# A change to a kernel

A Trainium2 kernel in raw Bass. Each change is traced through the code before it is run; then its result is given, and at the end why.

## The inputs

The reference program's inputs, by name, type and shape:

~~~text
x: float32 [8, 512, 256]
cond_256: float32 [8, 64]
L0_cond_Wd: float32 [128, 256]
L0_cond_bd: float32 [128]
L0_cond_Wu: float32 [256, 128]
L0_cond_bu: float32 [256]
L0_cond_Wdd: float32 [32768, 64]
L0_cond_bdd: float32 [32768]
L0_cond_Wdu: float32 [32768, 64]
L0_cond_bdu: float32 [32768]
L1_cond_norm_w: float32 [256, 64]
L1_cond_up_w: float32 [2048, 256]
L1_cond_down_w: float32 [256, 1024]
L2_cond_weight: float32 [256]
L2_cond_bias: float32 [256]
L2_cond_lin_w: float32 [256, 64]
L2_cond_lin_b: float32 [256]
L3_cond_attn_gamma_w: float32 [256, 64]
L3_cond_attn_beta_w: float32 [256, 64]
L3_cond_W_q: float32 [256, 256]
L3_cond_W_k: float32 [256, 256]
L3_cond_W_v: float32 [256, 256]
L3_cond_W_o: float32 [256, 256]
L3_cond_attn_alpha_w: float32 [256, 64]
L3_cond_ffn_gamma_w: float32 [256, 64]
L3_cond_ffn_beta_w: float32 [256, 64]
L3_cond_gate_w: float32 [1024, 256]
L3_cond_hidden_w: float32 [1024, 256]
L3_cond_out_w: float32 [256, 1024]
L3_cond_out_b: float32 [256]
L3_cond_ffn_alpha_w: float32 [256, 64]
~~~

## The kernel

This version passes the check below. Parts that the changes do not touch are left out, as marked.

~~~python
import numpy as np
import concourse.bass as bass
from concourse import mybir
from contextlib import ExitStack
F32 = mybir.dt.float32
F32R = mybir.dt.float32r
BF16 = mybir.dt.bfloat16
ALU = mybir.AluOpType
ACT = mybir.ActivationFunctionType
AX = mybir.AxisListType
P = 128
NB = 8
L = 512
D = 256
DC = D // P
TT = L // P
# ... lines 17 to 20 left out
NH = 16
DH = D // NH
DMA = 16
ROUND = 12582912.0
V_SCALE, V_AGAMMA, V_ABETA, V_FGAMMA, V_FBETA, NV = range(6)
# ... lines 26 to 38 left out
def column(cvec, v, c, b):
    o = (v * DC + c) * NB + b
# ... lines 41 to 51 left out
def build(nc, x, x_t, cond_block, cond_t, cond_w, wdd_t, wdu_t, base_w, bd, rows, down_t,
          pieces, eye, out, stop_after=9):
    with ExitStack() as whole:
# ... lines 55 to 63 left out
        k.bank = [whole.enter_context(nc.psum_tensor(f"bank{i}", [P, 512], F32))
                  for i in range(8)]
        k.passed = k.sem("passed")
        k.xres = sb("xres", [P, NB, TT * D], F32)
        k.ident = sb("ident", [P, P], F32)
        k.cvec = sb("cvec", [P, NV * DC * NB], F32)
        k.cond = sb("cond", [H, NB], F32)
# ... lines 71 to 73 left out
        with ExitStack() as mlp:
# ... lines 75 to 78 left out
            k.wdb = sb("wdb", [P, NB, DC * BN], F32, mlp)
            k.wub = sb("wub", [P, NB, D], F32, mlp)
# ... lines 81 to 84 left out
            k.b2 = sb("b2", [P, NB, D], F32, mlp)
# ... lines 86 to 102 left out
def prepare(k, stack):
# ... lines 104 to 119 left out
    scratch = nc.dram_tensor("delta_scratch", (2, 2, NB, NC, 4, 512), F32, kind="Internal").ap()
# ... lines 121 to 137 left out
    with nc.Block() as block:
# ... lines 139 to 174 left out
        def _(act):
            act.wait_ge(down_in, DMA)
            act.activation(junk, down, ACT.Abs, accum_out=small[:, 0:1]).then_inc(abs_ready, 1)
            for b in range(NB):
# ... lines 179 to 181 left out
            for c in range(2 * NC):
# ... lines 183 to 187 left out
                act.activation(delta[:, c % NC, :], bank[c % 4][:, :], ACT.Copy)\
                   .then_inc(delta_evac, 1)
                if c % (NC // 2) == NC // 2 - 1:
# ... lines 191 to 193 left out
                    for j in range(4):
                        for half in range(2):
                            r = 32 * j + NB * half
                            act.dma_start(scratch[m, half, :, slots, j, :],
                                          delta[r:r + NB, slots, :])\
# ... lines 199 to 205 left out
                if c in up_at:
                    n = up_at[c]
                    act.wait_ge(up_in[n], DMA)
                    act.activation(part(k.up_hi, n), whole[:, n % 2, :], ACT.Copy)\
# ... lines 210 to 215 left out
        def _(dve):
# ... lines 217 to 227 left out
            link(dve.tensor_scalar(down, down, ROUND, 1.0, ALU.subtract, ALU.min))
# ... lines 229 to 231 left out
            link(dve.tensor_copy(k.cvec[:, :],
                                 bank[4][:, 0:NV * DC * NB]))
            sc = k.cvec[:, V_SCALE * DC * NB:(V_SCALE + 1) * DC * NB]
            link(dve.tensor_scalar_add(sc, sc, 1.0))
            dve.wait_ge(consts_in, 7 * DMA)
            for b in range(NB):
# ... lines 238 to 240 left out
            w_b = row[:, R_WEIGHT, :].unsqueeze(1).to_broadcast([P, NB, D])
            b_b = row[:, R_BIAS, :].unsqueeze(1).to_broadcast([P, NB, D])
            link(dve.tensor_tensor(k.w2[:, :], row[:, R_WEIGHT, :], row[:, R_WEIGHT, :],
                                   ALU.mult))
            dve.wait_ge(tanh_ready, NB)
# ... lines 246 to 252 left out
            for n in range(UPS):
                dve.wait_ge(hi_ready, n + 1)
                if n == UPS - 1:
                    dve.wait_ge(raw_in[0], 2 * DMA)
                    link(dve.scalar_tensor_tensor(
                        k.wdb[:, :, :], k.wdb[:, :, :], 0.1,
                        base[:, 0, :].unsqueeze(1).to_broadcast([P, NB, D]), ALU.mult, ALU.add))
                dve.tensor_tensor(part(k.up_lo, n), whole[:, n % 2, :], part(k.up_hi, n),
                                  ALU.subtract).then_inc(lo_ready, 1)
        @block.tensor
        def _(pe):
# ... lines 264 to 268 left out
            for v in range(NV):
                for c in range(DC):
                    o = (v * DC + c) * NB
                    last = pe.matmul(bank[4][:, o:o + NB], cw[:, v, c * P:(c + 1) * P],
                                     k.cond[:, :], start=True, stop=True)
            last.then_inc(cvec_mm, 1)
            for b in range(NB):
# ... lines 276 to 292 left out
def adapter_and_mlp(k, stack):
# ... lines 294 to 298 left out
    full = sb("full", [P, DC, 2 * P], F32, stack)
    relu = full[:, :, :].rearrange("p c t -> p (c t)")
# ... lines 301 to 337 left out
    LAST = NB - 1
    HP = PC // 2
    assert NB == 2 * NG
# ... lines 341 to 344 left out
    with k.nc.Block() as block:
        @block.sync
        def _(sp):
# ... lines 348 to 366 left out
            with sp.Fori(1, LAST) as b:
# ... lines 368 to 371 left out
            load_weights(LAST)
        @block.tensor
        def _(pe):
# ... lines 375 to 433 left out
            def body(b, first, last, ahead=True):
                for t in range(TT):
                    up(b, t, 0)
                    if t == 1 and not last:
                        adapter_up(b + 1)
                    if not (first and t < 2):
                        down(*((b - 1, t + 2) if t < 2 else (b, t - 2)))
                    if t == 0 and not last:
                        adapter_down(b + 1)
                    up(b, t, 1)
                    if not (first and t == 0):
                        quant_transposes(*((b - 1, 3) if t == 0 else (b, t - 1)))
                    if not last:
                        if t >= 2:
                            norm_transposes(b + 1, t - 2)
# ... lines 449 to 454 left out
            with pe.Fori(1, LAST - 1) as b:
                body(b, False, False)
            body(LAST - 1, False, False, False)
            body(LAST, False, True, False)
            down(LAST, 2)
            quant_transposes(LAST, 3)
            down(LAST, 3)
        @block.scalar
        def _(act):
# ... lines 464 to 475 left out
            def scaled(b, half):
# ... lines 477 to 482 left out
                for c in range(DC):
                    act.activation(full[:, c, :], f[:, c * 2 * P:(c + 1) * 2 * P], ACT.Copy,
                                   scale=column(k.cvec, V_SCALE, c, b))\
# ... lines 486 to 492 left out
            def split_weights(b):
                act.wait_ge(w_in, (b + 1) * DMA)
                act.activation(half_piece(k.wt_hi, b), xt_flat, ACT.Copy).then_inc(wt_hi_ready, 1)
            def copy_quant(b, t):
                act.wait_ge(qt_mm, b * 4 + t + 1)
                wait(act, y_mm, b * 4 + t)
                act.activation(quant_t[:, :, :], qt_view, ACT.Copy).then_inc(qt_ready, 1)
            def body(b, first, last, ahead=True):
                scaled(b, 1)
                if first:
                    split_weights(0)
                for t in range(TT):
                    gelu_of(b, t, 0)
                    if t == 0 and not last:
                        relu_of(b + 1)
                    gelu_of(b, t, 1)
                    if not (first and t == 0):
                        copy_quant(*((b - 1, 3) if t == 0 else (b, t - 1)))
                    if not last:
                        if t == 1:
                            mean_squares(b + 1)
                            split_weights(b + 1)
                        if t == 2:
                            scaled(b + 1, 0)
# ... lines 517 to 520 left out
            with act.Fori(1, LAST - 1) as b:
                body(b, False, False)
            body(LAST - 1, False, False, False)
            body(LAST, False, True, False)
            copy_quant(LAST, 3)
        @block.vector
        def _(dve):
# ... lines 528 to 556 left out
            def split_h(b, half):
                dve.wait_ge(full_ready, b * 4 + 2 * half + 2)
                wait(dve, value_mm, b * 8 + 4 * half - 4)
                dve.tensor_copy(h_hi[:, :, half * 2 * P:(half + 1) * 2 * P], full[:, :, :])\
# ... lines 561 to 568 left out
            def quantise(b, t):
# ... lines 570 to 587 left out
                dve.tensor_scalar(quant[:, :], act_out[:, :], ROUND, 127.0,
                                  ALU.subtract, ALU.min).then_inc(quant_ready, 1)
# ... lines 590 to 603 left out
            def centre(b):
                dve.wait_ge(rstd_ready, b + 1)
                for t in range(TT):
                    part = pick(k.xres, b, slice(t * D, (t + 1) * D))
                    dve.tensor_scalar(part, part, mv[:, t, 0:1], rstd[:, t:t + 1], ALU.subtract,
                                      ALU.mult).then_inc(xc_ready, 1)
            def body(b, first, last, ahead=True):
                split_h(b, 1)
                if first:
                    split_inputs(1)
                for t in range(TT):
                    product(b, t, 0)
                    if t == 2 and not first:
                        centre(b - 1)
                    if not (first and t < 2):
                        add_mlp(*((b - 1, t + 2) if t < 2 else (b, t - 2)))
                    if t == 0 and not last:
                        split_relu(b + 1)
                    if t == 1 and not last:
                        add_adapter(b + 1)
                    product(b, t, 1)
                    quantise(b, t)
                    if not last:
                        if t == 1:
                            normalise(b + 1)
                        if t == 2:
                            split_h(b + 1, 0)
                            if ahead:
                                split_inputs(b + 2)
# ... lines 633 to 639 left out
            with dve.Fori(1, LAST - 1) as b:
                body(b, False, False)
            body(LAST - 1, False, False, False)
            body(LAST, False, True, False)
            add_mlp(LAST, 2)
            add_mlp(LAST, 3)
            centre(LAST)
        @block.gpsimd
        def _(pool):
            def lo(out, value, hi, sem):
                alone(pool, k.passed)
                pool.tensor_tensor(out, value, hi, ALU.subtract)\
# ... lines 652 to 682 left out
            def split_h(b, half):
                pool.wait_ge(hh_ready, b * 2 + half + 1)
                lo(h_lo[:, :, half * 2 * P:(half + 1) * 2 * P], full[:, :, :],
# ... lines 686 to 711 left out
            def body(b, first, last, ahead=True):
                split_h(b, 1)
                if first:
                    rest_weights(0)
                    split_inputs(1)
                if not last:
                    add_bias(b + 1)
                    split_relu(b + 1)
                if not first:
                    norm_scale(b - 1)
                if not last:
                    rms_of(b + 1)
                    rest_weights(b + 1)
                if not last:
                    split_h(b + 1, 0)
                if ahead:
                    split_inputs(b + 2)
                if not first:
                    condition(b - 1)
# ... lines 731 to 736 left out
            with pool.Fori(1, LAST - 1) as b:
                body(b, False, False)
            body(LAST - 1, False, False, False)
            body(LAST, False, True, False)
            norm_scale(LAST)
            condition(LAST)
def transformer(k, stack):
    nc, bank, sb = k.nc, k.bank, k.sb
    STEPS, QUADS = NH * TT, NH // 4
# ... lines 746 to 754 left out
    heads = sb("heads", [P, TT, D], F32, stack)
    split = sb("split", [P, 2, 2 * L], F32, stack)
    xn_a = split[:, 0].rearrange("p (t d) -> p t d", t=TT)
    full_a = split[:, 1].rearrange("p (c t) -> p c t", c=DC)
    act_t = [sb(f"exit_{n}", [P, DC, L], F32R, stack) for n in ("hi", "lo")]
# ... lines 760 to 777 left out
    scratch = nc.dram_tensor("qk_scratch", (NB, 2, 2, 2, P, L), F32, kind="Internal").ap()
    S, ST = bank[0:2], bank[2:4]
    PV, T, M = bank[4], bank[5], bank[6:8]
# ... lines 781 to 785 left out
    a_xt, a_full, a_hi, a_lo = s("a_xt"), s("a_full"), s("a_hi"), s("a_lo")
# ... lines 787 to 796 left out
    cond_ready, alpha_mm, alpha_ready = s("cond_ready"), s("alpha_mm"), s("alpha_ready")
    ab_ready, o_mm, o_hi, o_lo = s("ab_ready"), s("o_mm"), s("o_hi"), s("o_lo")
    wo_mm, wo_scaled, x4_ready = s("wo_mm"), s("wo_scaled"), s("x4_ready")
    c_ms, c_mse, c_rms, c_xn = s("c_ms"), s("c_mse"), s("c_rms"), s("c_xn")
    c_xt, c_full, c_hi, c_lo = s("c_xt"), s("c_full"), s("c_hi"), s("c_lo")
    x4b_ready = s("x4b_ready")
    gate_mm, hid_mm, tanh_ready, silu_ready = s("gate_mm"), s("hid_mm"), s("t_tanh"), s("silu")
    hid_ready, hid_hi, hid_lo = s("hid_ready"), s("hid_hi"), s("hid_lo")
    out_mm, out_scaled, x5_ready, stored = s("out_mm"), s("out_sc"), s("x5_ready"), s("stored")
    LAST = NB - 1
# ... lines 807 to 817 stand in the diff
        n = step + LEAD
        return (b + n // STEPS, n % STEPS // 16, n % 16)
    with nc.Block() as block:
        @block.sync
        def _(sp):
            def store_qk(b, n):
                sp.wait_ge(qk_hi, b * 4 + n + 1)
                sp.wait_ge(qk_lo, b * 4 + n + 1)
                dst = scratch[b:b + 1] if isinstance(b, int) else scratch[bass.ds(b, 1)]
                sp.dma_start(dst[:, n // 2, n % 2].rearrange("o h q t -> q (o h) t"),
                             split[:, n % 2].rearrange("q (h t) -> q h t", h=2))\
                  .then_inc(qk_out[n % 2], DMA)
            def load_stacks(b, g):
# ... lines 831 to 833 left out
                wait(sp, st_mm, (b - 1) * STEPS + 16 * g + 16)
                src = scratch[b:b + 1] if isinstance(b, int) else scratch[bass.ds(b, 1)]
                for which, dst, parts in ((0, stack_q, (0, 0, 1)), (1, stack_k, (0, 1, 0))):
                    for a in range(2):
                        for i, hl in enumerate(parts):
                            r = 64 * a + DH * i
                            rows = src[:, which, a, hl, 32 * g:32 * g + 32, :]
# ... lines 841 to 851 left out
            def store_out(b, half):
                sp.wait_ge(x5_ready, b * 2 + half + 1)
# ... lines 854 to 858 left out
            def body(b, entry, attend, leave, leave_before):
                if attend:
                    load_stacks(b, 3)
                if leave_before:
                    store_out(b - 2, 1)
                if attend:
                    store_max(b, 1)
                if entry:
                    for n in range(4):
                        store_qk(b + 1, n)
                    load_stacks(b + 1, 0)
                if attend:
                    store_max(b, 2)
                if entry:
                    load_stacks(b + 1, 1)
                if attend:
                    store_max(b, 3)
                if entry:
                    load_stacks(b + 1, 2)
                if leave:
                    store_out(b - 1, 0)
                if entry:
                    store_max(b + 1, 0)
# ... lines 882 to 892 left out
            with sp.Fori(2, LAST) as b:
                body(b, True, True, True, True)
            body(LAST, False, True, True, True)
            body(NB, False, False, True, True)
            store_out(LAST, 1)
            sp.wait_ge(stored, 2 * NB * DMA)
        @block.tensor
        def _(pe):
            last_use = {}
            def claim(which, taken_by, value):
                wait(pe, *last_use[which])
                last_use[which] = (taken_by, value)
            def transposes(out, src, c, done):
                for t in range(TT):
                    last = pe.transpose(out[:, t * P:(t + 1) * P], src[:, t, c * P:(c + 1) * P],
                                        k.ident[:, :])
# ... lines 909 to 916 stand in the diff
                claim(n % 2, qk_lo, b * 4 + n + 1)
                for c in range(DC):
                    o = n // 2 * 512 + c * 256 + n % 2 * P
                    last = matmul3(pe, M[n % 2][:, :], pair(W, o, P), [x[:, c, :] for x in h_t],
                                   c == 0, c == DC - 1)
                last.then_inc(qk_mm, 1)
            def token_major(out, left, t, o, done):
                for i in range(2):
                    for c in range(DC):
# ... lines 926 to 929 left out
            def project_v(b, i):
                claim(i, vn_ready, b * 2 + i + 1)
                token_major(M[i], h_t, 2 * i, 1024, v_mm)
            def scores(b, g, i):
                j, t = divmod(i, 4)
                n = b * STEPS + 16 * g + i
# ... lines 936 to 942 left out
            def max_transpose(b, g):
                pe.wait_ge(max_ready, b * STEPS + 16 * g + 16)
                claim("T", minus_ready, b * 4 + g + 1)
                pe.transpose(T[0:16, 0:P], maxes[:, g % 2, :], k.ident[:, :])\
                  .then_inc(max_mm, 1)
            def scores_t(b, g, i):
                t, j = divmod(i, 4)
                n = b * STEPS + 16 * g + i
# ... lines 951 to 957 left out
            def weigh_values(b, g, t):
                pe.wait_ge(exp_ready, b * STEPS + 16 * g + 4 * t + 4)
# ... lines 960 to 967 left out
            def head_transposes(b, g):
                pe.wait_ge(ht_ready, b * 4 + g + 1)
                claim("T", heads_ready, b * 4 + g + 1)
                for t in range(TT):
                    last = pe.transpose(T[:, t * P:(t + 1) * P], heads_t[:, t * P:(t + 1) * P],
                                        k.ident[:, :])
                last.then_inc(heads_mm, 1)
            def alpha_rows(b):
                pe.wait_ge(cond_ready, b + 1)
                claim("T", alpha_ready, b + 1)
                pe.matmul(T[:, :], cond_b[:, 0:1].to_broadcast([H, P]), alpha_w[:, :],
# ... lines 979 to 986 stand in the diff
                claim(i, wo_scaled, b * 2 + i + 1)
                token_major(M[i], act_t, 2 * i, 1536, wo_mm)
            def exit_transposes(b, c):
                pe.wait_ge(c_xn, b * 4 + 4)
                claim("T", c_full, b * 2 + c + 1)
                transposes(T, xn_c, c, c_xt)
            def mlp_in(b, half, i, which):
                n = b * 8 + half * 4 + i
                if i == 0 and half == 0:
                    pe.wait_ge(c_hi, b + 1)
                    pe.wait_ge(c_lo, b + 1)
                claim(which, (silu_ready, hid_ready)[which], n + 1)
                for e in range(2):
                    for c in range(DC):
                        o = c * FF + (2 * i + e) * P
                        last = matmul3(pe, M[which][:, e * 2 * P:(e + 1) * 2 * P],
                                       [w[:, G_GATE + which, o:o + P] for w in W],
                                       [x[:, c, half * 2 * P:(half + 1) * 2 * P] for x in act_t],
                                       c == 0, c == DC - 1)
                last.then_inc((gate_mm, hid_mm)[which], 1)
            def mlp_out(b, half, quarter):
                i, part = divmod(quarter, 2)
                if quarter == 0:
                    claim(1, out_scaled, b * 2 + half + 1)
                done = b * 8 + half * 4 + 2 * part + 2
                pe.wait_ge(hid_hi, done)
                pe.wait_ge(hid_lo, done)
                for m in range(4 * part, 4 * part + 4):
                    x = [y[:, m, i * P:(i + 1) * P] for y in hid]
                    last = matmul3(pe, M[1][:, i * D:(i + 1) * D], x,
                                   [w[:, G_OUT, m * D:(m + 1) * D] for w in W],
# ... lines 1018 to 1029 stand in the diff
                    g, i = divmod(step, 16)
                    if attend:
                        scores_t(b, g, i)
                        if entry or step + LEAD < STEPS:
                            scores(*ahead(b, step))
                    if i == 2 and (leave if g == 0 else attend):
                        weigh_values(*((b - 1, 3, 3) if g == 0 else (b, g - 1, 3)))
                    if attend and i in (6, 10, 14):
# ... lines 1038 to 1048 stand in the diff
                            exit_transposes(b - 1, EXIT_T.index(step))
                        name, half, n = unit(step)
                        if name in ("gate", "hidden"):
                            mlp_in(b - 1, half, n, int(name == "hidden"))
                        if name == "out":
                            mlp_out(b - 1, half, n)
                    if entry:
                        if step in ENTRY_T:
                            entry_transposes(b + 1, ENTRY_T.index(step))
                        if step in QK:
# ... lines 1059 to 1065 stand in the diff
            entry_transposes(0, 0)
            entry_transposes(0, 1)
            for n in range(4):
                project_qk(0, n)
            project_v(0, 0)
            project_v(0, 1)
            for n in range(LEAD):
# ... lines 1073 to 1084 stand in the diff
                ms, done, out = ((rms_a, a_ms, junk[:, :]), (rms_c, c_ms, xn_c[:, 0, :]))[which]
                if which == 1:
                    wait(act, hid_ready, b * 8)
                for t in range(TT):
                    if which == 1:
                        act.wait_ge(x4_ready, b * 2 + t // 2 + 1)
                    wait(act, done, b * 4 + t)
                    wait(act, (a_mse, c_mse)[which], b)
                    act.activation(out, pick(k.xres, b, slice(t * D, (t + 1) * D)),
                                   ACT.Square, accum_out=ms[:, 0, t:t + 1]).then_inc(done, 1)
            def modulate(b, c, which):
                if which == 0:
                    act.wait_ge(a_xt, b * 2 + c + 1)
                    wait(act, qk_out[1], b * 2 * DMA)
                    full, done, v = full_a, a_full, V_AGAMMA
                else:
                    act.wait_ge(c_xt, b * 2 + c + 1)
# ... lines 1102 to 1108 stand in the diff
                act.wait_ge(qk_mm, b * 4 + n + 1)
                wait(act, qk_out[n % 2], (b * 2 + n // 2) * DMA)
                act.activation(split[:, n % 2, 0:L].bitcast(F32R), M[n % 2][:, :], ACT.Copy)\
                   .then_inc(qk_hi, 1)
            def copy_v(b, i):
                act.wait_ge(v_mm, b * 2 + i + 1)
                wait(act, v_ready, b)
                act.activation(
                    v_next[:, 2 * i:2 * i + 2, 0:NH * VW]
                    .rearrange("p t (h c) -> p t h c", c=VW)[:, :, :, 0:DH],
                    M[i][:, :].rearrange("p (t h c) -> p t h c", t=2, c=DH), ACT.Copy)\
                   .then_inc(vn_ready, 1)
            def exp(b, g, i):
                t, j = divmod(i, 4)
                act.wait_ge(st_mm, b * STEPS + 16 * g + i + 1)
                if j == 0:
                    wait(act, pv_mm, b * 16 + g * 4 + t - 1)
                act.activation(probs[:, t % 2, j, :], ST[i % 2][:, :], ACT.Exp, scale=DH ** -0.5)\
                   .then_inc(exp_ready, 1)
            def copy_heads(b, g):
                act.wait_ge(pv_mm, b * 16 + g * 4 + 4)
                wait(act, heads_mm, b * 4 + g)
                act.activation(heads_t[:, :], PV[:, :], ACT.Copy).then_inc(ht_ready, 1)
            def copy_alpha(b):
                act.wait_ge(alpha_mm, b + 1)
                wait(act, out_scaled, b * 2)
                act.activation(alpha[:, :, :].rearrange("p a d -> p (a d)"), T[:, :], ACT.Copy)\
                   .then_inc(alpha_ready, 1)
# ... lines 1137 to 1143 stand in the diff
                wait(act, hid_ready, n)
                act.activation(gate, M[0][:, :], ACT.Tanh, scale=0.5).then_inc(tanh_ready, 1)
            def split_hidden(b, half, i):
                n = b * 8 + half * 4 + i
                act.wait_ge(hid_ready, n + 1)
                wait(act, out_mm, b * 2 + half)
                act.activation(hid[0][:, 2 * i:2 * i + 2, :].rearrange("p c t -> p (c t)"),
                               hidden[:, i % 2, :], ACT.Copy).then_inc(hid_hi, 1)
            def body(b, entry, attend, leave):
                for step in range(STEPS):
                    g, i = divmod(step, 16)
                    if attend:
                        exp(b, g, i)
# ... lines 1157 to 1166 stand in the diff
                            modulate(b - 1, EXIT_T.index(step), 1)
                        name, half, n = unit(step - 2)
                        if name == "hidden":
                            split_hidden(b - 1, half, n)
                        name, half, n = unit(step)
                        if name == "gate":
                            tanh(b - 1, half, n)
                    if entry:
                        if step == 0:
                            mean_squares(b + 1, 0)
                        if step in ENTRY_T:
                            modulate(b + 1, ENTRY_T.index(step), 0)
                        if step - 1 in QK:
                            split_qk(b + 1, QK.index(step - 1))
                        if step - 1 in V:
                            copy_v(b + 1, V.index(step - 1))
# ... lines 1183 to 1192 left out
            with act.Fori(2, LAST) as b:
                body(b, True, True, True)
            body(LAST, False, True, True)
            body(NB, False, False, True)
        @block.vector
        def _(dve):
            def normalise(b, which):
                if which == 0:
                    dve.wait_ge(a_rms, b + 1)
                    wait(dve, qk_out[0], b * 2 * DMA)
                    rms, xn, done = rms_a, xn_a, a_xn
                else:
                    dve.wait_ge(c_rms, b + 1)
                    wait(dve, hid_ready, b * 8)
                    wait(dve, x5_ready, b * 2)
# ... lines 1208 to 1211 left out
            def round_full(b, which):
                if which == 0:
                    dve.wait_ge(a_full, b * 2 + 2)
# ... lines 1215 to 1217 left out
                else:
                    dve.wait_ge(c_full, b * 2 + 2)
                    dve.wait_ge(wo_mm, b * 2 + 2)
                    dve.tensor_copy(act_t[0][:, :, :], full_c[:, :, :]).then_inc(c_hi, 1)
            def rest_qk(b, n):
                dve.wait_ge(qk_hi, b * 4 + n + 1)
                dve.tensor_tensor(split[:, n % 2, L:2 * L].bitcast(F32R), M[n % 2][:, :],
                                  split[:, n % 2, 0:L].bitcast(F32R), ALU.subtract)\
# ... lines 1226 to 1230 left out
            def find_max(b, g, i):
                j, t = divmod(i, 4)
                dve.wait_ge(score_mm, b * STEPS + 16 * g + i + 1)
# ... lines 1234 to 1238 left out
            def negate_max(b, g):
                dve.wait_ge(max_mm, b * 4 + g + 1)
                wait(dve, minus_in[g % 2], (b * 2 + g // 2) * 2 * DMA)
                dve.tensor_scalar_mul(minus_max[:, g % 2, :], T[0:16, 0:P], -1.0)\
                   .then_inc(minus_ready, 1)
            def divide_heads(b, g):
                view = T[:, :].rearrange("p (t j r) -> p t j r", t=TT, r=32)
# ... lines 1246 to 1249 left out
                if g == 0:
                    wait(dve, o_mm, b * 2)
                out = heads[:, :, 4 * DH * g:4 * DH * (g + 1)]
                dve.tensor_tensor(out.rearrange("p t (j r) -> p t j r", j=4),
                                  view[:, :, :, 0:DH],
                                  inverse[:, :, :].unsqueeze(3).to_broadcast([P, TT, 4, DH]),
                                  ALU.mult).then_inc(heads_ready, 1)
            def copy_cond(b):
                wait(dve, alpha_mm, b)
                src = k.cond[:, b:b + 1] if isinstance(b, int) else k.cond[:, bass.ds(b, 1)]
# ... lines 1260 to 1266 stand in the diff
                    dve.wait_ge(alpha_ready, b + 1)
                    dve.wait_ge(wo_mm, b * 2 + i + 1)
                    bank_i = M[i]
                    wait(dve, *((x4_ready, b * 2 + 1) if i else (x5_ready, b * 2)))
                else:
                    dve.wait_ge(out_mm, b * 2 + i + 1)
                    bank_i = M[1]
                    wait(dve, *((x5_ready, b * 2 + 1) if i else (x4_ready, b * 2 + 2)))
                dve.tensor_tensor(scaled, bank_i[:, :].rearrange("p (t d) -> p t d", t=2),
                                  alpha[:, which, :].unsqueeze(1).to_broadcast([P, 2, D]),
                                  ALU.mult).then_inc((wo_scaled, out_scaled)[which], 1)
            def silu(b, half, i):
                dve.wait_ge(tanh_ready, b * 8 + half * 4 + i + 1)
                dve.scalar_tensor_tensor(gate, gate, 1.0, M[0][:, :], ALU.add, ALU.mult)\
                   .then_inc(silu_ready, 1)
            def times_hidden(b, half, i):
                n = b * 8 + half * 4 + i
                dve.wait_ge(hid_mm, n + 1)
                dve.wait_ge(silu_ready, n + 1)
                free = n - 1 if half or i else n
                wait(dve, hid_hi, free)
# ... lines 1288 to 1294 stand in the diff
                        find_max(*ahead(b, step))
                    if step == 3 and attend:
# ... lines 1297 to 1302 stand in the diff
                        if step - 1 in OUT_T:
                            rest_o(b - 1, OUT_T.index(step - 1))
                        if step - 1 in WO:
                            scale(b - 1, WO.index(step - 1), 0)
                        if step == 17:
                            normalise(b - 1, 1)
                        if step == EXIT_T[1] + 1:
                            round_full(b - 1, 1)
                        name, half, n = unit(step - 1)
                        if name == "gate":
                            silu(b - 1, half, n)
                        if name == "hidden":
                            times_hidden(b - 1, half, n)
                        if name == "out" and n == 3:
                            scale(b - 1, half, 1)
# ... lines 1318 to 1328 stand in the diff
            normalise(0, 0)
            round_full(0, 0)
            for n in range(4):
                rest_qk(0, n)
            for n in range(LEAD):
# ... lines 1334 to 1345 stand in the diff
                ms, summed, with_eps, done, used = (
                    (rms_a, a_ms, a_mse, a_rms, a_xn), (rms_c, c_ms, c_mse, c_rms, c_xn))[which]
                pool.wait_ge(summed, b * 4 + 4)
                alone(pool, k.passed)
                pool.tensor_scalar(ms[:, 1, :], ms[:, 0, :], 1.0 / D, 1e-6, ALU.mult, ALU.add)\
                    .then_inc(with_eps, 1)
                pool.wait_ge(with_eps, b + 1)
                wait(pool, used, b * 4)
                alone(pool, k.passed)
                pool.tensor_tensor(ms[:, 2, :], ms[:, 1, :], k.mhalf[:, :], ALU.pow)\
                    .then_inc(done, 1)
            def rest(out, value, hi, done):
                alone(pool, k.passed)
                pool.tensor_tensor(out, value, hi, ALU.subtract)\
                    .then_inc(done, 1)
            def bias_row(b):
                pool.wait_ge(alpha_ready, b + 1)
                wait(pool, x4b_ready, b)
                alone(pool, k.passed)
                pool.tensor_tensor(alpha_bias[:, :], alpha[:, 1, :], out_bias[:, :], ALU.mult)\
                    .then_inc(ab_ready, 1)
            def add_scaled(b, i, ready, done):
                pool.wait_ge(ready, b * 2 + i + 1)
                part = pick(k.xres, b, slice(i * 512, i * 512 + 512))
                alone(pool, k.passed)
                pool.tensor_tensor(part, scaled.rearrange("p t d -> p (t d)"), part, ALU.add)\
                    .then_inc(done, 1)
            def add_bias(b):
                pool.wait_ge(ab_ready, b + 1)
                pool.wait_ge(c_xn, b * 4 + 4)
                part = pick(k.xres, b, slice(None)).rearrange("p (t d) -> p t d", t=TT)
                alone(pool, k.passed)
                pool.tensor_tensor(part, part,
                                   alpha_bias[:, :].unsqueeze(1).to_broadcast([P, TT, D]),
                                   ALU.add).then_inc(x4b_ready, 1)
            def rest_hidden(b, half, i):
                pool.wait_ge(hid_hi, b * 8 + half * 4 + i + 1)
# ... lines 1383 to 1397 stand in the diff
                    add_bias(b - 1)
                    pool.wait_ge(c_hi, b)
                    rest(act_t[1][:, :, :], full_c[:, :, :], act_t[0][:, :, :], c_lo)
                    for name, half, n in units:
# ... lines 1402 to 1421 stand in the diff
    arrays = lay_out(inputs)
    nc = bacc.Bacc("TRN2", target_bir_lowering=False, num_devices=1)
    args = [nc.dram_tensor(name, a.shape, mybir.dt.from_np(a.dtype), kind="ExternalInput").ap()
            for name, a in arrays.items()]
    args.append(nc.dram_tensor("out", (NB, L, D), F32, kind="ExternalOutput").ap())
    build(nc, *args)
    result = run_bass_kernel_spmd(nc, [arrays], core_ids=[0])
    return result.results[0]["out"]
def lay_out(inputs):
    g = {name: np.asarray(a) for name, a in inputs.items()}
    w = lambda name: g["L3_cond_" + name]
    cond_t = g["cond_256"].T
    cond_block = np.zeros((P, 32), np.float32)
    cond_block[:H, 0:NB] = cond_t
    cond_block[H:, NB:2 * NB] = cond_t
    cond_w = np.stack([m.T for m in (g["L1_cond_norm_w"], w("attn_gamma_w"), w("attn_beta_w"),
                                     w("ffn_gamma_w"), w("ffn_beta_w"), g["L2_cond_lin_w"],
                                     w("attn_alpha_w"), w("ffn_alpha_w"))], axis=1)
    on_d = lambda m: m.T.reshape(DC, P, -1).transpose(1, 0, 2)
    wdd_t = g["L0_cond_Wdd"].reshape(BN, DC, P, H).transpose(1, 3, 2, 0).reshape(P, -1)
    wdu_t = g["L0_cond_Wdu"].reshape(D, 2, BN // 2, H).transpose(1, 3, 2, 0).reshape(P, -1)
    base_w = np.stack([on_d(g["L0_cond_Wd"]).reshape(P, -1),
                       on_d(g["L0_cond_bdd"].reshape(BN, D)).reshape(P, -1),
                       g["L0_cond_Wu"].T, g["L0_cond_bdu"].reshape(D, BN).T], axis=1)
# ... lines 1446 to 1448 left out
    on_f = lambda m: m.T.reshape(FC, P, D).transpose(1, 0, 2).reshape(P, -1)
    up = on_d(g["L1_cond_up_w"])
    heads = lambda m: m.T.reshape(DC, P, NH // 2, 2, DH).transpose(1, 0, 3, 2, 4).reshape(P, -1)
    qkvo = np.concatenate([heads(w("W_q")), heads(w("W_k")), on_d(w("W_v")).reshape(P, -1),
# ... lines 1453 to 1462 left out
~~~

## The check

Each version is built for the chip and then run in the instruction-level simulator with its race detector on. The run must end, and the outputs must be finite and agree with the reference within bounds. A version can fail by a data race, a semaphore race, a deadlock, NaN or inf, wrong values, a read of memory that it has not written, or a refusal by the build. The simulator fills memory that was never written with NaN and refuses most reads of bytes that still belong to an earlier tile.

## Change 1, to the kernel above

~~~diff
--- before.py
+++ after.py
@@ -807,11 +807,15 @@
     units = [(n, 0, i) for i in range(4) for n in ("gate", "hidden")]
     units += [("out", 0, 0), ("gate", 1, 0)] + [("out", 0, i) for i in range(1, 4)]
     units += [("hidden", 1, 0)] + [(n, 1, i) for i in range(1, 4) for n in ("gate", "hidden")]
-    units += [("out", 1, 0), (None, 0, 0)] + [("out", 1, i) for i in range(1, 4)]
     first_unit = 26
+    OUT_1 = (1, 3, 5, 7)
     ENTRY_T, QK, V = (3, 4), (14, 16, 18, 20), (22, 24)
-    OUT_T, WO, EXIT_T = (8, 9), (11, 12), (19, 22)
-    at_step = {first_unit + u * (STEPS - first_unit) // len(units): u for u in range(len(units))}
+    OUT_T, ALPHA, WO, EXIT_T = (8, 9), 10, (11, 12), (19, 22)
+    T_FILL = (M[0], T)
+    NEGATE = 12
+    last_unit = STEPS - 3
+    at_step = {first_unit + u * (last_unit - first_unit) // (len(units) - 1): u
+               for u in range(len(units))}
     def unit(step):
         return units[at_step[step]] if step in at_step else (None, 0, 0)
     def ahead(b, step):
@@ -909,8 +913,8 @@
                 last.then_inc(done, 1)
             def entry_transposes(b, c):
                 pe.wait_ge(a_xn, b * 4 + 4)
-                claim(c, a_full, b * 2 + c + 1)
-                transposes(M[c], xn_a, c, a_xt)
+                claim((0, "T")[c], a_full, b * 2 + c + 1)
+                transposes(T_FILL[c], xn_a, c, a_xt)
             def project_qk(b, n):
                 pe.wait_ge(a_hi, b + 1)
                 pe.wait_ge(a_lo, b + 1)
@@ -979,8 +983,8 @@
                           start=True, stop=True).then_inc(alpha_mm, 1)
             def out_transposes(b, c):
                 pe.wait_ge(heads_ready, b * 4 + 4)
-                claim(c, o_lo, b * 2 + c + 1)
-                transposes(M[c], heads, c, o_mm)
+                claim((0, "T")[c], o_lo, b * 2 + c + 1)
+                transposes(T_FILL[c], heads, c, o_mm)
             def project_o(b, i):
                 pe.wait_ge(o_hi, b * 2 + 2)
                 pe.wait_ge(o_lo, b * 2 + 2)
@@ -1018,12 +1022,12 @@
                                    m == 0, m == FC - 1)
                 if quarter == 3:
                     last.then_inc(out_mm, 1)
-            def body(b, entry, attend, leave):
+            def body(b, entry, attend, leave, leave_before):
                 last_use["T"] = (minus_ready, b * 4 + 1) if attend else (heads_ready, b * 4 - 1)
                 if leave:
                     wait(pe, vn_ready, b * 2 + 2 if attend else b * 2)
                     last_use[0] = (silu_ready, (b - 1) * 8)
-                    last_use[1] = (out_scaled, (b - 1) * 2)
+                    last_use[1] = (hid_ready, (b - 1) * 8)
                 elif entry:
                     last_use[0], last_use[1] = (vn_ready, b * 2 + 1), (vn_ready, b * 2 + 2)
                 for step in range(STEPS):
@@ -1038,11 +1042,13 @@
                         weigh_values(b, g, (i - 6) // 4)
                     if i == 5 and (leave if g == 0 else attend):
                         head_transposes(*((b - 1, 3) if g == 0 else (b, g - 1)))
+                    if leave_before and step in OUT_1:
+                        mlp_out(b - 2, 1, OUT_1.index(step))
                     if leave:
-                        if step == 0:
-                            alpha_rows(b - 1)
                         if step in OUT_T:
                             out_transposes(b - 1, OUT_T.index(step))
+                        if step == ALPHA:
+                            alpha_rows(b - 1)
                         if step in WO:
                             project_o(b - 1, WO.index(step))
                         if step in EXIT_T:
@@ -1059,7 +1065,7 @@
                             project_qk(b + 1, QK.index(step))
                         if step in V:
                             project_v(b + 1, V.index(step))
-                    if i == 10 and attend and (entry or g < 3):
+                    if i == NEGATE and attend and (entry or g < 3):
                         max_transpose(*((b, g + 1) if g < 3 else (b + 1, 0)))
             pe.wait_ge(params_in, 2 * DMA)
             last_use["T"] = last_use[0] = last_use[1] = (params_in, 0)
@@ -1073,12 +1079,14 @@
                 scores(0, n // 16, n % 16)
                 if n == 20:
                     max_transpose(0, 0)
-            body(0, True, True, False)
-            body(1, True, True, True)
+            body(0, True, True, False, False)
+            body(1, True, True, True, False)
             with pe.Fori(2, LAST) as b:
-                body(b, True, True, True)
-            body(LAST, False, True, True)
-            body(NB, False, False, True)
+                body(b, True, True, True, True)
+            body(LAST, False, True, True, True)
+            body(NB, False, False, True, True)
+            for quarter in range(4):
+                mlp_out(LAST, 1, quarter)
         @block.scalar
         def _(act):
             def mean_squares(b, which):
@@ -1102,7 +1110,7 @@
                     wait(act, hid_hi, b * 8)
                     wait(act, hid_lo, b * 8)
                     full, done, v = full_c, c_full, V_FGAMMA
-                act.activation(full[:, c, :], (M[c] if which == 0 else T)[:, :], ACT.Identity,
+                act.activation(full[:, c, :], (T_FILL[c] if which == 0 else T)[:, :], ACT.Identity,
                                scale=column(k.cvec, v, c, b),
                                bias=column(k.cvec, v + 1, c, b)).then_inc(done, 1)
             def split_qk(b, n):
@@ -1137,7 +1145,7 @@
             def split_o(b, c):
                 act.wait_ge(o_mm, b * 2 + c + 1)
                 wait(act, hid_mm, b * 8)
-                act.activation(act_t[0][:, c, :], M[c][:, :], ACT.Copy).then_inc(o_hi, 1)
+                act.activation(act_t[0][:, c, :], T_FILL[c][:, :], ACT.Copy).then_inc(o_hi, 1)
             def tanh(b, half, i):
                 n = b * 8 + half * 4 + i
                 act.wait_ge(gate_mm, n + 1)
@@ -1157,10 +1165,10 @@
                     if i == 3 and (leave if g == 0 else attend):
                         copy_heads(*((b - 1, 3) if g == 0 else (b, g - 1)))
                     if leave:
-                        if step == 1:
-                            copy_alpha(b - 1)
                         if step in OUT_T:
                             split_o(b - 1, OUT_T.index(step))
+                        if step == ALPHA:
+                            copy_alpha(b - 1)
                         if step == 14:
                             mean_squares(b - 1, 1)
                         if step in EXIT_T:
@@ -1260,7 +1268,7 @@
                 dve.tensor_copy(cond_b[:, :], src).then_inc(cond_ready, 1)
             def rest_o(b, c):
                 dve.wait_ge(o_hi, b * 2 + c + 1)
-                dve.tensor_tensor(act_t[1][:, c, :], M[c][:, :], act_t[0][:, c, :], ALU.subtract)\
+                dve.tensor_tensor(act_t[1][:, c, :], T_FILL[c][:, :], act_t[0][:, c, :], ALU.subtract)\
                    .then_inc(o_lo, 1)
             def scale(b, i, which):
                 if which == 0:
@@ -1288,7 +1296,7 @@
                 wait(dve, hid_lo, free)
                 dve.scalar_tensor_tensor(hidden[:, i % 2, :], M[1][:, :], 0.5, gate, ALU.mult,
                                          ALU.mult).then_inc(hid_ready, 1)
-            def body(b, entry, attend, leave):
+            def body(b, entry, attend, leave, leave_before):
                 for step in range(STEPS):
                     g, i = divmod(step, 16)
                     if attend and (entry or step + LEAD < STEPS):
@@ -1297,6 +1305,8 @@
                         move_v(b)
                     if i == 6 and (leave if g == 0 else attend):
                         divide_heads(*((b - 1, 3) if g == 0 else (b, g - 1)))
+                    if leave_before and step == OUT_1[3] + 1:
+                        scale(b - 2, 1, 1)
                     if leave:
                         if step == 0:
                             copy_cond(b - 1)
@@ -1318,11 +1328,11 @@
                     if entry:
                         if step == 1:
                             normalise(b + 1, 0)
-                        if step == ENTRY_T[1] + 1:
+                        if step == OUT_1[3] + 1:
                             round_full(b + 1, 0)
                         if step - 1 in QK:
                             rest_qk(b + 1, QK.index(step - 1))
-                    if i == 11 and attend and (entry or g < 3):
+                    if i == NEGATE + 1 and attend and (entry or g < 3):
                         negate_max(*((b, g + 1) if g < 3 else (b + 1, 0)))
             ones = stack_k[:, :, :].bitcast(F32)
             dve.memset(ones, 1.0).then_inc(set_ready, 1)
@@ -1334,12 +1344,13 @@
                 find_max(0, n // 16, n % 16)
                 if n == 20:
                     negate_max(0, 0)
-            body(0, True, True, False)
-            body(1, True, True, True)
+            body(0, True, True, False, False)
+            body(1, True, True, True, False)
             with dve.Fori(2, LAST) as b:
-                body(b, True, True, True)
-            body(LAST, False, True, True)
-            body(NB, False, False, True)
+                body(b, True, True, True, True)
+            body(LAST, False, True, True, True)
+            body(NB, False, False, True, True)
+            scale(LAST, 1, 1)
         @block.gpsimd
         def _(pool):
             def rms(b, which):
@@ -1383,15 +1394,16 @@
                 rest(hid[1][:, 2 * i:2 * i + 2, :].rearrange("p c t -> p (c t)"),
                      hidden[:, i % 2, :],
                      hid[0][:, 2 * i:2 * i + 2, :].rearrange("p c t -> p (c t)"), hid_lo)
-            def body(b, entry, leave):
+            def body(b, entry, leave, leave_before):
                 if entry:
                     rms(b + 1, 0)
-                if leave:
-                    bias_row(b - 1)
+                if leave_before:
+                    add_scaled(b - 2, 1, out_scaled, x5_ready)
                 if entry:
                     pool.wait_ge(a_hi, b + 2)
                     rest(h_t[1], full_a, h_t[0], a_lo)
                 if leave:
+                    bias_row(b - 1)
                     for i in range(2):
                         add_scaled(b - 1, i, wo_scaled, x4_ready)
                     rms(b - 1, 1)
@@ -1402,20 +1414,20 @@
                         if name == "hidden":
                             rest_hidden(b - 1, half, n)
                         if name == "out" and n == 3:
-                            if half == 0:
-                                pool.wait_ge(x4b_ready, b)
+                            pool.wait_ge(x4b_ready, b)
                             add_scaled(b - 1, half, out_scaled, x5_ready)
             pool.memset(v_next[:, :, :], 1.0).then_inc(set_ready, 1)
             pool.wait_ge(params_in, 2 * DMA)
             rms(0, 0)
             pool.wait_ge(a_hi, 1)
             rest(h_t[1], full_a, h_t[0], a_lo)
-            body(0, True, False)
-            body(1, True, True)
+            body(0, True, False, False)
+            body(1, True, True, False)
             with pool.Fori(2, LAST) as b:
-                body(b, True, True)
-            body(LAST, False, True)
-            body(NB, False, True)
+                body(b, True, True, True)
+            body(LAST, False, True, True)
+            body(NB, False, True, True)
+            add_scaled(LAST, 1, out_scaled, x5_ready)
 def kernel(**inputs):
     import concourse.bacc as bacc
     from concourse.bass_utils import run_bass_kernel_spmd
~~~

### Trace

1. Hunks in order.
- Setup: the half-1 "out" units leave `units`; adds `OUT_1 = (1, 3, 5, 7)`, `ALPHA = 10`, `T_FILL = (M[0], T)`, `NEGATE = 12`; units are spread over steps 26 to 61.
- PE `entry_transposes`, `out_transposes`: c = 1 goes to T (bank 5) instead of M[1] (bank 7).
- PE body: `mlp_out(b - 2, 1, q)` at `OUT_1` on M[1]; `alpha_rows` moves from step 0 to 10; `max_transpose` i = 10 to 12; the start value of `last_use[1]` changes; a four-quarter tail is added.
- ACT: `modulate` and `split_o` read `T_FILL[c]`; `copy_alpha` moves from step 1 to 10.
- DVE: `rest_o` reads `T_FILL[c]`; `scale(b - 2, 1, 1)` at step 8; `round_full(b+1, 0)` from 5 to 8; `negate_max` to 13; tail `scale`.
- Pool: `add_scaled(b - 2, 1, ...)` near the body start; `bias_row` after the a_lo rest; the x4b wait becomes unconditional; tail `add_scaled`.

2. Unit table. The list has 8 + 5 + 7 = 20 entries. `26 + u*35//19` gives distinct steps; u = 19, ("hidden", 1, 3), lands on 61. DVE uses `unit(step - 1)`, so 62; ACT `unit(step - 2)`, so 63. All fit in 0..63 and nothing falls out of the body. `if name == "out" and n == 3` now fires for half 0 only, so half 1 must come from the new lines, once per batch.

3. Count of half 1. `leave_before` is false for bodies 0 and 1, true for 2..6 (`Fori(2, LAST)`), LAST = 7 and NB = 8. Those do batches 0..6; the tails do batch 7 on PE, DVE and Pool. The order for out_mm, out_scaled and x5_ready is (0,0) in body 1, then (0,1), (1,0) in body 2, and so on: the order behind `b * 2 + half + 1`. Each has one incrementing engine among the printed lines. The counts hold.

4. M[1] at a body's start, b = 3. The last user in body 2 is hidden(1,1,3), claimed as (hid_ready, 1*8+7+1 = 16). `last_use[1] = (hid_ready, (b - 1) * 8)` gives 16. `mlp_out(1, 1, 0)` at step 1 claims it, records out_scaled 1*2+2 = 4. Body 1: the value is 0, but M[1] last held V of batch 1; `wait(pe, vn_ready, b * 2 + 2 ...)` closes it. Tail after body 8: the dictionary still holds hid_ready 7*8+8 = 64, right.

5. Does anything write M[1] between steps 1 and 7? Entry transposes at 3 and 4 now use M[0] and T; head transposes use T at 5; PV is another bank. The quarters run i = 0 m 0..3, i = 0 m 4..7, then i = 1. The second start flag clears the has_written bits of the bank, not data (the Trainium skill's PSUM page), and the i = 0 group is finished by then. The next M[1] claim is `project_o(b-1, 1)` at step 12, which waits out_scaled 4, from DVE step 8. No overlap.

6. Is `hid` still intact at the late read? `mlp_out` waits hid_hi and hid_lo up to (b-2)*8+8, supplied by ACT step 63 and Pool's last unit of the former body. A later writer, `split_hidden(b-1, 0, 0)`, has `wait(act, out_mm, b * 2 + half)`, (b-1)*2, which includes out (b-2,1). In `rest_hidden`, hid[1] is written only after hid_hi. The full_c backing lines are left out, but `modulate(..., 1)` waits c_xt, issued on PE after step 7, and matmuls complete in program order (TensorE page). Likely intact.

7. Bank T through body b = 3. Start: minus_ready 13, set by negate (3,0) in body 2. Step 4 entry c=1 claims it, records a_full 10. Step 5 head transposes wait a_full 10 (ACT step 4), record heads_ready 12. Step 9 out transposes wait 12 (DVE step 6), record o_lo 6. Step 10 alpha rows wait o_lo 6 (DVE step 10), record alpha_ready 3. Step 12 max transpose waits alpha_ready 3 (ACT step 10), records minus_ready 14. Then step 19 exit transposes wait for that. Every value names the true last reader. In body NB the start is heads_ready 31, from group 2 of LAST at step 53, again the last use. The prologue's max_transpose(0,0) waits a_full 2.

8. Could ACT and DVE read T together? `rest_o` waits o_hi, so it follows `split_o`; `copy_alpha` follows alpha_mm, which needed o_lo. Each DVE tensor_tensor has one PSUM input, T or M[0], as the PSUM page requires. M[0]: entry c=0 recorded a_full, out c=0 waits it and records o_lo; project_o(0) waits o_lo.

9. Late alpha. `copy_alpha(b-1)` waits `out_scaled, b * 2`, that is (b-1)*2, so scale (b-2,1,1) has read the old alpha. Pool's read in bias_row(b-2) precedes x4b, which precedes x5 half 0 via `pool.wait_ge(x4b_ready, b)`, which scale i = 1 waits for. DVE's first new reader at step 12 waits alpha_ready. Closed.

10. `scaled` and xres. scale(b-2,1,1) waits x5_ready (b-2)*2+1; scale(b-1,0,0) waits x5_ready (b-1)*2, exactly the new Pool add. xres half 1 was last written by add_bias, whose x4b count Pool waited on in the former body. The storage lines behind `scaled` are left out. What is visible: xn_c is written at step 14 after x4_ready and at 17 after x5_ready.

11. Deadlock? Chain at step 8: PE step 7 needs only earlier DVE/ACT/Pool work; DVE scale gets out_mm, Pool add_scaled follows `rms(b+1, 0)` (ACT step 0), then a_hi from round_full, placed after scale in DVE's step 8. Pool's order matches. SP's body already has `store_out(b - 2, 1)` after `load_stacks(b, 3)` and before `store_max(b, 1)`. It now blocks until about step 8, while store_max(b,1) needs negate at DVE 13 and feeds scores_t from step 16. Does PE before step 8 need a later SP load? Groups 0..2 of b come from the preceding SP body and group 3 stands ahead of the store. No cycle.

12. Later max transpose. max_transpose(b,1) needs maxima through index 31; the prologue fires at n == 20, so LEAD is at least 21 and index 31 is found by step 10, before 12. Maxes parity: group 3 begins at step 48 - LEAD; LEAD itself is left out, though `maxes` writing lines are too, so reuse cannot be followed fully. Two extra steps matter only if LEAD is near 36. ALPHA 10 on PE needs DVE step 10, whose find_max takes scores issued earlier in PE step 10: no cycle.

13. a_hi at step 8 and a_lo after the Pool add both precede project_qk at 14, which waits for both. Symbolic b - 2 goes through `pick` on Pool, with a Fori minimum of 0 for the batch.

14. Forecast: nothing found fails. The riskiest access is the four deferred `mlp_out` quarters on M[1]; `claim(1, out_scaled, ...)` with start value (hid_ready, (b-1)*8) closes it, and split_hidden's out_mm wait keeps that writer off their input. What remains is the left-out aliases. A pass is expected.

Verdict before the run: it passes the check (chance of passing: 88 in 100).

### Result

The version passed the check.

## Why change 1 passed

A near version deadlocked:

~~~text
DeadlockException: Deadlock detected!
simulate(): machine quiescent with 5 timeline(s) still parked — deadlock:
  Core 0: ACT waits for PE, PE waits for ACT.
  The program has branches, so an instruction said to be still to come may never run.
  Core 0: ACT is stuck at I-7666 (RegisterAlu, just before kernel.py:1111): a_xt (Sem184) is 6 and must be >= 7. PE I-4918 (Matmult, kernel.py:909) would add 1, but comes 18 instructions after I-4894, where PE is stuck; 1 more instruction would add to it.
[cut]
~~~

From that version to this one:

~~~diff
--- before.py
+++ after.py
@@ -814,5 +814,7 @@
     T_FILL = (M[0], T)
     NEGATE = 12
-    at_step = {first_unit + u * (STEPS - first_unit) // len(units): u for u in range(len(units))}
+    last_unit = STEPS - 3
+    at_step = {first_unit + u * (last_unit - first_unit) // (len(units) - 1): u
+               for u in range(len(units))}
     def unit(step):
         return units[at_step[step]] if step in at_step else (None, 0, 0)
~~~

The tight place is the end of the body. PE runs a unit at its own step, DVE at `unit(step - 1)`, ACT's copy at `unit(step - 2)`, and `range(STEPS)` ends at 63. So ("hidden", 1, 3), unit 19 of 0 to 19, must start by step 61. `last_unit = STEPS - 3` with `// (len(units) - 1)` gives 26 + 19*35//19 = 61, and ACT's `split_hidden` falls on 63.

The near version gives 26 + 19*38//20 = 62. DVE still runs at 63, but ACT would need step 64, so that `split_hidden` is never issued. Batch 0 then gets 7 `hid_hi` increments in body 1.

In body 2, `mlp_out(0, 1, 0)` needs 6 and passes; quarter 1, at step 3, needs 8. It stands before `entry_transposes(3, 0)`, which would raise a_xt. ACT waits in `modulate(3, 0, 0)` for a_xt 3*2+0+1 = 7: the message's "6 and must be >= 7". PE's wait is not named; `hid_hi` is likely.

The kernel before change 1 had 25 units, so unit 19 stood at 26 + 19*38//25 = 54. The rule comes from the code.

On a chip. No chip run of this version is shown, and a pass in the simulator leaves that open.

The trace in hindsight. The forecast was right. Step 2 decided it: it followed the last hidden unit through PE 61, DVE 62 and ACT 63, the place where the near version broke. Step 14 ranked the deferred `mlp_out` quarters on M[1] as riskiest. The near run stopped, likely, in one of them, but through a missing `hid_hi` increment, not through a bank claim.

Steps 6, 10, 11 and 12 lean on left-out lines: the full_c backing, the storage of `scaled`, `store_max`, and LEAD with the `maxes` writes. The pass settles those doubts for the simulator's check only.

To carry over. When a table of units is respread over a loop and other engines follow it by `unit(step - 1)` and `unit(step - 2)`, compute the last unit's step plus the largest offset and check that it is still inside the loop.
